# Running the first round of each final solve on rounded fp32r operands through a third chain record

A Trainium2 kernel in raw Bass, reviewed for correctness before it was run.

## The reference

~~~python
import numpy as np
import jax
import jax.numpy as jnp
def _softmax(x, axis=-1):
    return jax.nn.softmax(x, axis=axis)
def _gelu(x):
    return jax.nn.gelu(x, approximate=True)
def _silu(x):
    return jax.nn.silu(x)
def _sigmoid(x):
    return jax.nn.sigmoid(x)
def _layernorm(x, axis=-1, eps=1e-05):
    m = jnp.mean(x, axis=axis, keepdims=True)
    v = jnp.var(x, axis=axis, keepdims=True)
    return (x - m) / jnp.sqrt(v + eps)
def _scatter_add(tgt, idx, src, axis=0):
    return tgt.at[idx].add(src)
def _segment_sum(src, seg, n):
    return jax.ops.segment_sum(src, seg, n)
kernel_name = 'mk_macaron_d1_jaxref_r8_1c05da'
def setup_inputs(seed: int=0):
    np.random.seed(seed)
    _w = jnp.asarray
    def _L0_attn_setup():
        import jax, jax.numpy as jnp
        import numpy as np
        LR = 0.001
        def _mlp(params, h):
            W1, b1, W2, b2 = params
            return jax.nn.silu(h @ W1 + b1) @ W2 + b2
        key = jax.random.key(seed)
        ks = jax.random.split(key, 6)
        B, S, D = (8, 256, 128)
        sc = 1.0 / np.sqrt(D)
        x = jax.random.normal(ks[0], (B, S, D), dtype=jnp.float32)
        W_Q = jax.random.normal(ks[1], (D, D), dtype=jnp.float32) * sc
        W_KV = jax.random.normal(ks[2], (D, 2 * D), dtype=jnp.float32) * sc
        W1 = jax.random.normal(ks[3], (D, D), dtype=jnp.float32) * sc
        b1 = jnp.zeros((D,), dtype=jnp.float32)
        W2 = jax.random.normal(ks[4], (D, D), dtype=jnp.float32) * sc
        b2 = jnp.zeros((D,), dtype=jnp.float32)
        return {'x': x, 'W_Q': W_Q, 'W_KV': W_KV, 'W1': W1, 'b1': b1, 'W2': W2, 'b2': b2}
    _L0_attn_in = _L0_attn_setup()
    def _L0_ffn_setup():
        import jax, jax.numpy as jnp
        import numpy as np
        TOP_K = 2
        def _mlp(x, w_fc, w_proj):
            return jnp.square(jax.nn.relu(x @ w_fc.T)) @ w_proj.T
        key = jax.random.key(seed)
        ks = jax.random.split(key, 6)
        B, S, D, E = (4, 256, 128, 8)
        d_ff = 4 * D
        x = jax.random.normal(ks[0], (B, S, D), dtype=jnp.float32)
        router_w = jax.random.normal(ks[1], (E, D), dtype=jnp.float32) * 0.02
        w_fc = jax.random.normal(ks[2], (E, d_ff, D), dtype=jnp.float32) * 0.02
        w_proj = jax.random.normal(ks[3], (E, D, d_ff), dtype=jnp.float32) * 0.02
        shared_fc = jax.random.normal(ks[4], (d_ff, D), dtype=jnp.float32) * 0.02
        shared_proj = jax.random.normal(ks[5], (D, d_ff), dtype=jnp.float32) * 0.02
        return {'x': x, 'router_w': router_w, 'w_fc': w_fc, 'w_proj': w_proj, 'shared_fc': shared_fc, 'shared_proj': shared_proj}
    _L0_ffn_in = _L0_ffn_setup()
    _d = {'L0_attn_x': _L0_attn_in['x'], 'L0_attn_W_Q': _L0_attn_in['W_Q'], 'L0_attn_W_KV': _L0_attn_in['W_KV'], 'L0_attn_W1': _L0_attn_in['W1'], 'L0_attn_b1': _L0_attn_in['b1'], 'L0_attn_W2': _L0_attn_in['W2'], 'L0_attn_b2': _L0_attn_in['b2'], 'L0_ffn_router_w': _L0_ffn_in['router_w'], 'L0_ffn_w_fc': _L0_ffn_in['w_fc'], 'L0_ffn_w_proj': _L0_ffn_in['w_proj'], 'L0_ffn_shared_fc': _L0_ffn_in['shared_fc'], 'L0_ffn_shared_proj': _L0_ffn_in['shared_proj']}
    _x0 = _d['L0_attn_x']
    _d['L0_attn_x'] = jax.random.normal(jax.random.fold_in(jax.random.key(seed), 1), (2, 1024, 128), dtype=_x0.dtype)
    del _x0
    return _d
def reference(L0_attn_x, L0_attn_W_Q, L0_attn_W_KV, L0_attn_W1, L0_attn_b1, L0_attn_W2, L0_attn_b2, L0_ffn_router_w, L0_ffn_w_fc, L0_ffn_w_proj, L0_ffn_shared_fc, L0_ffn_shared_proj):
    def _L0_attn_ref(x, W_Q, W_KV, W1, b1, W2, b2):
        import jax, jax.numpy as jnp
        import numpy as np
        LR = 0.001
        def _mlp(params, h):
            W1, b1, W2, b2 = params
            return jax.nn.silu(h @ W1 + b1) @ W2 + b2
        kv = x @ W_KV
        k, v = jnp.split(kv, 2, axis=-1)
        k = jnp.swapaxes(k, 0, 1)
        v = jnp.swapaxes(v, 0, 1)
        def loss_fn(params, k_t, v_t):
            return jnp.mean((_mlp(params, k_t) - v_t) ** 2)
        def step(params, kvt):
            k_t, v_t = kvt
            g = jax.grad(loss_fn)(params, k_t, v_t)
            new_params = tuple((p - LR * gp for p, gp in zip(params, g)))
            return (new_params, None)
        params, _ = jax.lax.scan(step, (W1, b1, W2, b2), (k, v))
        q = x @ W_Q
        return _mlp(params, q)
    def _L0_ffn_ref(x, router_w, w_fc, w_proj, shared_fc, shared_proj):
        import jax, jax.numpy as jnp
        import numpy as np
        TOP_K = 2
        def _mlp(x, w_fc, w_proj):
            return jnp.square(jax.nn.relu(x @ w_fc.T)) @ w_proj.T
        B, S, D = x.shape
        E = router_w.shape[0]
        T = B * S
        flat = x.reshape(T, D)
        logits = flat @ router_w.T
        probs = jax.nn.softmax(logits.astype(jnp.float32), axis=-1)
        topk_p, topk_i = jax.lax.top_k(probs, TOP_K)
        topk_w = (topk_p / jnp.maximum(topk_p.sum(-1, keepdims=True), 1e-09)).astype(flat.dtype)
        combine = jnp.zeros((T, E), dtype=flat.dtype)
        combine = combine.at[jnp.arange(T)[:, None], topk_i].add(topk_w)
        out = jnp.zeros_like(flat)
        for e in range(E):
            out = out + _mlp(flat, w_fc[e], w_proj[e]) * combine[:, e:e + 1]
        out = out + _mlp(flat, shared_fc, shared_proj)
        return out.reshape(B, S, D)
    x = L0_attn_x
    x = x + 0.5 * _L0_ffn_ref(_layernorm(x, axis=-1), L0_ffn_router_w, L0_ffn_w_fc, L0_ffn_w_proj, L0_ffn_shared_fc, L0_ffn_shared_proj)
    x = x + _L0_attn_ref(_layernorm(x, axis=-1), L0_attn_W_Q, L0_attn_W_KV, L0_attn_W1, L0_attn_b1, L0_attn_W2, L0_attn_b2)
    x = x + 0.5 * _L0_ffn_ref(_layernorm(x, axis=-1), L0_ffn_router_w, L0_ffn_w_fc, L0_ffn_w_proj, L0_ffn_shared_fc, L0_ffn_shared_proj)
    return x
_drawn_inputs = setup_inputs
def setup_inputs(seed=0):
    import zlib
    import numpy as np
    out = dict(_drawn_inputs(seed))
    spreads = {'L0_attn_b1': (0.0, 0.1), 'L0_attn_b2': (0.0, 0.1)}
    factors = {'L0_attn_W_KV': 4.576,
     'L0_ffn_router_w': 3.979,
     'L0_ffn_w_fc': 3.785,
     'L0_ffn_w_proj': 3.454}
    for name, (base, spread) in spreads.items():
        noise = np.random.default_rng([zlib.crc32(name.encode()), seed]).standard_normal(out[name].shape)
        drawn = base * np.exp(spread * noise) if base else spread * noise
        out[name] = jnp.asarray(drawn.astype(out[name].dtype))
    for name, factor in factors.items():
        out[name] = (out[name] * factor).astype(out[name].dtype)
    return out
~~~

## The kernel before

This version passed the check below.

Parts that the change does not touch are left out, as marked.

~~~python
from contextlib import ExitStack
from dataclasses import dataclass, field
from typing import Any
import concourse.bass as bass
from concourse import mybir
ALU = mybir.AluOpType
ACT = mybir.ActivationFunctionType
AX = mybir.AxisListType
F32 = mybir.dt.float32
F32R = mybir.dt.float32r
I32 = mybir.dt.int32
U32 = mybir.dt.uint32
P = 128
B = 2
S = 1024
T = B * S
STEPS = P // B
NBLK = T // P
GRP = 4
NG = NBLK // GRP
COLS = GRP * P
E = 8
TOPK = 2
FJ = 4
F = FJ * P
NS = NBLK
NT = T * TOPK // P + E - 1
NTILES = NS + NT
NQ = (NT + GRP - 1) // GRP
ROW = P + 2
PAD_ROW = 1 << 20
PER_WORD = 8
NWORDS = (NT + PER_WORD - 1) // PER_WORD
YBUFS = 4
NLOADS = 3
AHEAD = 3
ROUNDS = 3
FIRST_AHEAD = 4
STAGE = max(NT * ROW + TOPK * T, 4 * T + 2 * COLS)
KEY_PARTS = 5
XLOADS = 2
LN_BANK = (3, 4, 5, 7)
TOL = 3e-5
LR = 1e-3
GRAD = LR * 2.0 / (B * P)
EPS = 1e-5
@dataclass
class Chain:
    h_bank: Any
    y_bank: Any
    d_bank: Any
    t_bank: Any
    k: Any
    kk: Any
    a: Any
    th: Any
    rows: Any
    e: Any
    ed: Any
# ... lines 60 to 96 left out
def mk_macaron(nc, x, wq, wkv, w1, b1, w2, w2t, b2, router, experts, out):
    with ExitStack() as ctx:
        def sb(name, shape, dt=F32):
            return ctx.enter_context(nc.sbuf_tensor(name, shape, dt))
        def psum(name):
            return ctx.enter_context(nc.psum_tensor(name, [P, 512], F32))
        def sem(name):
            return ctx.enter_context(nc.semaphore(name))
# ... lines 105 to 164 left out
        lnT_hi, lnT_lo = rounded[:, 0, :], rounded[:, 1, :]
        k_r = rounded[:, 0, :]
        kk_r = rounded[:, 1, :].rearrange("p (b d) -> p b d", d=P)
        tileT = sb("tileT", [P, 2, COLS])
        relu = sb("relu", [P, 2, F])
# ... lines 170 to 174 left out
        k_rows = stage[:, 2 * T:3 * T].rearrange("p (b d) -> p b d", d=P)
        kk = stage[:, 3 * T:4 * T].rearrange("p (b d) -> p b d", d=P)
        query_w1 = wkv_sb[:, 0:P]
        tiles = stage[:, 0:NT * ROW].rearrange("p (t c) -> p t c", c=ROW)
        y_rows = stage[:, NT * ROW:NT * ROW + TOPK * T].rearrange("p (k n) -> p k n", k=TOPK)
        q_out = stage[:, 4 * T:4 * T + 2 * COLS].rearrange("p (b n) -> p b n", n=COLS)
        ahead_ed = sb("ahead_ed", [P, 3, 2, P], F32R)
        ahead_a, ahead_e, ahead_w1, ahead_w2 = (
            sb(n, [P, P], F32R) for n in ("ahead_a", "ahead_e", "ahead_w1", "ahead_w2"))
        ahead_aa, ahead_ee = (sb(n, [P, 3, P], F32R) for n in ("ahead_aa", "ahead_ee"))
        ahead_w2t = sb("ahead_w2t", [P, P], F32R)
        ahead_rows = sb("ahead_rows", [P, P + 2], F32R)
        ahead_th, ahead_u, ahead_slope, last_a, last_e, last_th, last_u, last_slope = (
            sq[:, n // FJ, n % FJ * P:(n % FJ + 1) * P] for n in range(8))
        ahead_b1, ahead_b1_half, ahead_b2 = (sb(n, [P, 1]) for n in ("ahead_b1", "ahead_b1_half", "ahead_b2"))
        last_rows = sb("last_rows", [P, P + 2])
        last_ed = sb("last_ed", [P, 3, 2, P])
        last_aa, last_ee = (sb(n, [P, 2, P]) for n in ("last_aa", "last_ee"))
        b1_half = sb("b1_half", [P, 1])
        gap, gap_sq, new_sq = (relu[:, n // 2, n % 2 * 2 * P:(n % 2 + 1) * 2 * P].rearrange("p (a d) -> p a d", d=P)
                               for n in range(3))
        squares = y_out
        slots_dram = [nc.dram_tensor(f"slots_dram{f}", (NT * P, ROW), F32) for f in range(2)]
        y_dram = nc.dram_tensor("y_dram", (TOPK * T, P), F32)
        norms = sb("norms", [P, 4])
        nrm = sb("nrm", [1, 4])
        good = sb("good", [1, 2])
        n_good = sb("n_good", [1, 1])
        flag = sb("flag", [1, 1], I32)
        x_in = [sem(f"x_in{h}") for h in range(XLOADS)]
        weights_in = sem("weights_in")
        consts_made = sem("consts_made")
# ... lines 207 to 265 left out
        ahead_upd2 = sem("ahead_upd2")
        params_done = sem("params_done")
        gap_made = sem("gap_made")
        gap_squared = sem("gap_squared")
# ... lines 270 to 296 left out
        def chain_sems(name):
            return {n: sem(f"{name}_{n}") for n in (
                "h_done", "a_done", "th_done", "y_done", "t_done", "aa_mm", "aa_done", "rows_done", "e_done",
                "u_done", "slope_done", "da_done", "ee_mm", "ee_done", "et_done", "erows_done", "d_done")}
        krow_now, slope = last_ee[:, 0, :], last_ee[:, 1, :]
        v_now, sg = last_aa[:, 0, :], last_aa[:, 1, :]
        a_t, a_rows, e_t, ed_rows = last_a, last_rows[:, 0:P], last_e, last_ed
        slope_u, slope_rows = last_u, last_slope
        ahead = Chain(bank[0], bank[1], bank[2], bank[3], k_r, kk_r, ahead_a[:], ahead_th[:], ahead_rows, ahead_e[:],
                      ahead_ed, ahead_aa, ahead_ee, ahead_u[:], ahead_slope[:], ahead_w1[:], ahead_w2[:],
                      ahead_w2t[:], ahead_b1[:], ahead_b1_half[:], ahead_b2[:], **chain_sems("ahead"))
        final = Chain(bank[4], bank[5], bank[6], bank[7], k_t, kk, last_a[:], last_th[:], last_rows, last_e[:],
                      last_ed, last_aa, last_ee, last_u[:], last_slope[:], w1_sb[:], w2_sb[:],
                      w2t_sb[:], b1_sb[:], b1_half[:], b2_sb[:], **chain_sems("final"))
        def dve_link(dve, ins, at):
            at[0] += 1
            ins.then_inc(dve_step, 1)
            dve.wait_ge(dve_step, at[0])
        def silu_rest(dst, pre, bias, gate):
            return nc.vector.scalar_tensor_tensor(dst, pre, bias, gate, ALU.add, ALU.mult)
        def col(block):
            return bass.ds(block * P, P)
        def rsqrt(dve, at, n):
            X, Y, Z = rs_x[:, 0:n], rs_y[:, 0:n], rs_t[:, 0:n]
            dve_link(dve, nc.vector.tensor_scalar(Z.bitcast(I32), X.bitcast(I32), 1, None, ALU.logical_shift_right), at)
            dve_link(dve, nc.vector.tensor_scalar(Y.bitcast(I32), Z.bitcast(I32), -1.0, float(0x5F3759DF),
                                                  ALU.mult, ALU.add), at)
# ... lines 324 to 327 left out
        def norm_stats(dve, at, g):
# ... lines 329 to 331 left out
            last.then_inc(dve_step, 1)
            return at[0]
        def norm_moments(dve, at, g, stats_there):
            dve.wait_ge(dve_step, stats_there)
# ... lines 336 to 339 left out
        def norm_scale(dve, at):
            dve.wait_ge(dve_step, at[0])
            dve_link(dve, nc.vector.tensor_scalar(rs_x[:, 0:NBLK], mv[:, :, 1], EPS, None, ALU.add), at)
            rsqrt(dve, at, NBLK)
        def normalise(dve, at):
# ... lines 345 to 403 left out
        def add_out_rows(dve, g):
            dve.wait_ge(out_rows_done, g + 1)
            r = res[:].rearrange("p b d -> p (b d)")[:, g * COLS:(g + 1) * COLS]
            return nc.vector.tensor_tensor(r, r, bank[5][:], ALU.add).then_inc(res_done, 1)
        def tiles_of_buf(n):
            return (NT - n + YBUFS - 1) // YBUFS
# ... lines 410 to 473 left out
        def pe_tiles(pe, f):
            n0, r0, g0 = f * NTILES, f * NT, f * NG
            def shared_fc(i):
# ... lines 477 to 486 left out
                nc.tensor.matmul(wide, w_hi, lnT_lo[:, cols], start=False, stop=False)
                nc.tensor.matmul(wide, w_lo, lnT_hi[:, cols], start=False, stop=True).then_inc(fc_done, 1)
            def shared_project(i):
                g, j = i // FJ, i % FJ
# ... lines 491 to 632 left out
        def pe_key_part(pe, part, g):
# ... lines 634 to 643 left out
            elif part == 1:
# ... lines 645 to 647 left out
                nc.tensor.matmul(bank[5][:], wkv_sb[:, 0:P], ln_t[:, cols], start=True, stop=True)\
                  .then_inc(k_mm_done, 1)
            elif part == 2:
                if g:
                    pe.wait_ge(vcol_done, g)
                nc.tensor.matmul(bank[6][:], wkv_sb[:, P:2 * P], ln_t[:, cols], start=True, stop=True)\
                  .then_inc(v_mm_done, 1)
            elif part == 3:
                pe.wait_ge(kcol_done, g + 1)
                if g:
# ... lines 658 to 660 left out
                last.then_inc(kT_done, 1)
            else:
                pe.wait_ge(kcol_done, g + 1)
                for b in range(GRP):
# ... lines 665 to 667 left out
        def act_key_part(act, part, g):
            cols = slice(g * COLS, (g + 1) * COLS)
            if g == NG:
                return
            if part == 0:
                act.wait_ge(lnT_done, NG + g + 1)
                nc.scalar.copy(ln_t[:, cols], bank[4][:]).then_inc(lnT_copied, 1)
            elif part == 1:
                act.wait_ge(k_mm_done, g + 1)
                nc.scalar.copy(k_t[:, cols], bank[5][:]).then_inc(kcol_done, 1)
            elif part == 3:
                act.wait_ge(kT_done, g + 1)
                nc.scalar.copy(k_rows[:, g * GRP:(g + 1) * GRP, :].rearrange("p b d -> p (b d)"),
                               bank[7][:]).then_inc(krows_copied, 1)
        def dve_key_part(dve, part, g):
            if g == NG:
                return
            if part == 2:
                dve.wait_ge(v_mm_done, g + 1)
                nc.vector.tensor_copy(v_t[:, g * COLS:(g + 1) * COLS], bank[6][:]).then_inc(vcol_done, 1)
            elif part == 4:
                dve.wait_ge(kk_mm_done, g + 1)
                nc.vector.scalar_tensor_tensor(
                    kk[:, g * GRP:(g + 1) * GRP, :], bank[5][:].rearrange("p (b d) -> p b d", d=P), 1.0,
                    kmask[:].rearrange("p b t -> p (b t)").unsqueeze(1).to_broadcast([P, GRP, P]), ALU.add,
                    ALU.mult).then_inc(kk_done, 1)
        def pool_key_part(pool, part, g):
            if g == NG:
                return
            if part == 1:
                pool.wait_ge(kcol_done, g + 1)
                nc.gpsimd.tensor_copy(k_r[:, g * COLS:(g + 1) * COLS], k_t[:, g * COLS:(g + 1) * COLS])\
                  .then_inc(kr_done, 1)
            elif part == 4:
                pool.wait_ge(kk_done, g + 1)
                nc.gpsimd.tensor_copy(kk_r[:, g * GRP:(g + 1) * GRP, :], kk[:, g * GRP:(g + 1) * GRP, :])\
                  .then_inc(kkr_done, 1)
        START_PARAMS = ("b1_half", "ahead_w1", "ahead_b1_half", "ahead_b1", "ahead_w2", "ahead_b2", "ahead_w2t")
        PARAMS = ("w1", "b1_half", "b1", "ahead_w1", "ahead_b1_half", "ahead_b1", "w2", "b2", "ahead_w2", "ahead_b2",
                  "w2t", "ahead_w2t")
        AHEAD_PARAMS = tuple(name for name in PARAMS if name.startswith("ahead"))
        FINAL_PARAMS = tuple(name for name in PARAMS if not name.startswith("ahead"))
        def params_at(turn, name):
            if turn < 0:
                return START_PARAMS.index(name) + 1
            if turn == 0:
                return len(START_PARAMS) + AHEAD_PARAMS.index(name) + 1
            n = len(START_PARAMS) + len(AHEAD_PARAMS) + (turn - 1) * len(PARAMS)
            if turn == NBLK - 1:
                return n + FINAL_PARAMS.index(name) + 1
            return n + PARAMS.index(name) + 1
        def first_steps():
            steps = []
            for i in range(FIRST_AHEAD):
                to = 2 if i == FIRST_AHEAD - 1 else i % 2
                steps.append(Step(ahead, i, i, 0, to, steps[-1] if steps else None))
            return steps
        def turn_steps(turn):
            n = FIRST_AHEAD + AHEAD * turn
            earlier = Step(ahead, n - 1, n - 1, turn, 2)
            late, early = [], []
            for r in range(ROUNDS):
                late.append(Step(final, ROUNDS * turn + r, (ROUNDS - 1) * turn + r, turn, r,
                                 late[-1] if r else earlier, r < ROUNDS - 1))
                early.append(Step(ahead, n + r, n + r, turn + 1, r, early[-1] if r else None))
            return late, early if turn < NBLK - 1 else []
        def as_kind(step, ap):
            return ap.bitcast(F32) if step.chain is final and step.old.chain is ahead else ap
        def pe_h(pe, step, turn):
            x, old = step.chain, step.old
            k_now = x.k[:, col(step.block)]
            if step.m:
                pe.wait_ge(x.aa_done, step.m)
            if old is None or old.chain is not x:
                if x is final:
                    pe.wait_ge(old.chain.d_done, old.n + 1)
                    mm(x.h_bank, as_kind(step, old.chain.ed[:, old.to, 1, :]), x.kk[:, step.block, :], stop=False)
                if x is ahead or turn:
                    pe.wait_ge(params_done, params_at(turn, "ahead_w1" if x is ahead else "w1"))
                mm(x.h_bank, x.w1, k_now, start=x is ahead).then_inc(x.h_done, 1)
            else:
                mm(x.h_bank, x.w1, k_now, stop=False)
                pe.wait_ge(x.d_done, old.n + 1)
                mm(x.h_bank, x.ed[:, old.to, 1, :], x.kk[:, step.block, :], start=False).then_inc(x.h_done, 1)
        def pe_y(pe, step, turn):
            x, old = step.chain, step.old
            fresh = old is None or old.chain is not x
            if step.m:
                pe.wait_ge(x.ee_done, step.m)
            if old is not None:
                pe.wait_ge(old.chain.erows_done, old.n + 1)
                if fresh:
                    pe.wait_ge(old.chain.aa_done, old.m + 1)
                mm(x.y_bank, as_kind(step, old.chain.ed[:, old.to, 0, :]), as_kind(step, old.chain.aa[:, old.to, :]),
                   stop=False)
            pe.wait_ge(x.a_done, step.n + 1)
            if fresh and (x is ahead or turn):
                pe.wait_ge(params_done, params_at(turn, "ahead_w2" if x is ahead else "w2"))
            mm(x.y_bank, x.w2, x.a, start=old is None).then_inc(x.y_done, 1)
            if fresh and (x is ahead or turn):
                pe.wait_ge(params_done, params_at(turn, "ahead_w2t" if x is ahead else "w2t"))
            if step.n:
                pe.wait_ge(x.erows_done, step.n)
            nc.tensor.transpose(x.t_bank[:, 0:P], x.a.bitcast(F32), ident[:])
            pe.wait_ge(x.th_done, step.n + 1)
            nc.tensor.transpose(x.t_bank[:, P:2 * P], x.th, ident[:]).then_inc(x.t_done, 1)
            if step.products:
                mm(x.h_bank, x.a, x.a).then_inc(x.aa_mm, 1)
        def pe_da(pe, step):
            x, old = step.chain, step.old
            if old is not None:
                pe.wait_ge(x.rows_done, step.n + 1)
                pe.wait_ge(old.chain.ee_done, old.m + 1)
                mm(x.d_bank, as_kind(step, old.chain.ee[:, old.to, :]), x.rows[:, 0:P], stop=False)
            pe.wait_ge(x.e_done, step.n + 1)
            mm(x.d_bank, x.e, x.w2t, start=old is None).then_inc(x.da_done, 1)
        def pe_products(pe, step):
            x = step.chain
            if step.products:
                mm(x.y_bank, x.e, x.e).then_inc(x.ee_mm, 1)
            pe.wait_ge(x.rows_done, step.n + 1)
            pe.wait_ge(x.u_done, step.n + 1)
            nc.tensor.transpose(x.t_bank[:, 2 * P:3 * P], x.e.bitcast(F32), ident[:]).then_inc(x.et_done, 1)
        def pe_update1(pe, step, done):
            x = step.chain
            d_now = x.ed[:, step.to, 1, :]
            pe.wait_ge(x.d_done, step.n + 1)
            mm(x.d_bank, k_rows[:, step.block, :], d_now.bitcast(F32))
            nc.tensor.matmul(x.d_bank[:, P:P + 2], d_now, x.rows[:, P:P + 2], start=True, stop=True).then_inc(done, 1)
        def pe_update2(pe, step, done):
            x = step.chain
            e_now = x.ed[:, step.to, 0, :]
            pe.wait_ge(x.erows_done, step.n + 1)
            mm(x.t_bank, x.rows[:, 0:P], e_now)
            nc.tensor.matmul(x.t_bank[:, P:2 * P + 2], e_now, x.rows[:], start=True, stop=True).then_inc(done, 1)
        def act_silu(act, step, turn):
            x = step.chain
            act.wait_ge(x.h_done, step.n + 1)
            if step.old is None or step.old.chain is not x:
                if x is final and turn == 0:
                    act.wait_ge(params_done, params_at(-1, "b1_half"))
                else:
                    act.wait_ge(params_done, params_at(turn, "ahead_b1" if x is ahead else "b1"))
            nc.scalar.activation(x.a, x.h_bank[:, 0:P], ACT.Silu, bias=x.b1).then_inc(x.a_done, 1)
            nc.scalar.activation(x.th, x.h_bank[:, 0:P], ACT.Tanh, bias=x.b1_half, scale=0.5).then_inc(x.th_done, 1)
        def act_rows(act, step):
            x = step.chain
            act.wait_ge(x.t_done, step.n + 1)
            nc.scalar.copy(x.rows[:, 0:P], x.t_bank[:, 0:P]).then_inc(x.rows_done, 1)
        def act_erows(act, step, turn):
            x = step.chain
            act.wait_ge(x.et_done, step.n + 1)
            if x is final and turn:
                if step.to == ROUNDS - 2:
                    act.wait_ge(gap_made, turn)
                elif step.to == ROUNDS - 1:
                    act.wait_ge(new_squared, turn + 1)
            nc.scalar.copy(x.ed[:, step.to, 0, :], x.t_bank[:, 2 * P:3 * P]).then_inc(x.erows_done, 1)
        def dve_e(dve, step, turn):
            x = step.chain
            dve.wait_ge(x.y_done, step.n + 1)
            if step.old is None or step.old.chain is not x:
                if x is ahead or turn:
                    dve.wait_ge(params_done, params_at(turn, "ahead_b2" if x is ahead else "b2"))
            nc.vector.scalar_tensor_tensor(x.e, x.y_bank[:, 0:P], x.b2, v_t[:, col(step.block)], ALU.add,
                                           ALU.subtract).then_inc(x.e_done, 1)
            if step.products:
                dve.wait_ge(x.aa_mm, step.m + 1)
                nc.vector.scalar_tensor_tensor(x.aa[:, step.to, :], x.h_bank[:, 0:P], 1.0, mask, ALU.add,
                                               ALU.mult).then_inc(x.aa_done, 1)
            dve.wait_ge(x.rows_done, step.n + 1)
            nc.vector.scalar_tensor_tensor(x.u, x.rows[:, 0:P].bitcast(F32), 1.0, x.t_bank[:, P:2 * P], ALU.subtract,
                                           ALU.mult).then_inc(x.u_done, 1)
        def dve_d(dve, step):
            x = step.chain
            dve.wait_ge(x.da_done, step.n + 1)
            dve.wait_ge(x.slope_done, step.n + 1)
            nc.vector.scalar_tensor_tensor(x.ed[:, step.to, 1, :], x.slope, 1.0, x.d_bank[:, 0:P], ALU.subtract,
                                           ALU.mult).then_inc(x.d_done, 1)
        def dve_ee(dve, step):
            x = step.chain
            if step.products:
                dve.wait_ge(x.ee_mm, step.m + 1)
                nc.vector.tensor_tensor(x.ee[:, step.to, :], x.y_bank[:, 0:P], mask, ALU.mult).then_inc(x.ee_done, 1)
        def pool_slope(pool, step):
            x = step.chain
            pool.wait_ge(x.u_done, step.n + 1)
            nc.gpsimd.tensor_tensor(x.slope, x.u, x.rows[:, 0:P].bitcast(F32), ALU.subtract).then_inc(x.slope_done, 1)
        QY_BANK = (4, 6, 7, 0)
        def mm(out_bank, lhs_t, rhs, start=True, stop=True):
            return nc.tensor.matmul(out_bank[:, 0:P], lhs_t, rhs, start=start, stop=stop)
        mask = nmask[:].rearrange("p b t -> p (b t)")
        block = ctx.enter_context(nc.Block())
        @block.sync
        def _(sp):
            for h in range(XLOADS):
# ... lines 864 to 870 left out
            def fill(f):
                sp.dma_start(slots_dram[f].ap().rearrange("(t p) c -> p t c", p=P),
                             pad[:].unsqueeze(1).to_broadcast([P, NT, ROW])).then_inc(filled, 16)
            sp.wait_ge(consts_made, 2)
# ... lines 875 to 882 left out
            def sp_tiles(f):
                sp.wait_ge(scattered, 16 * TOPK * NBLK * (f + 1))
                by_slot = slots_dram[f].ap().rearrange("(t p) c -> p t c", p=P)
                for q in range(NQ):
                    t = slice(q * GRP, min((q + 1) * GRP, NT))
# ... lines 888 to 900 left out
        def _(pool):
# ... lines 902 to 943 left out
            def pool_tiles(f):
                pool.wait_ge(filled, 16 * (f + 1))
                pool.wait_ge(slots_done, f + 1)
                for k in range(TOPK):
                    for b in range(NBLK):
# ... lines 949 to 954 left out
                        nc.gpsimd.indirect_dma_start(slots_dram[f].ap(),
                                                     bass.IndirectOffsetOnAxis(slots[:, n:n + 1], 0),
                                                     rows[:, k, b, :], None, bounds_check=slot_limit,
                                                     oob_is_err=False).then_inc(scattered, 16)
                for t in range(NT):
                    pool.wait_ge(y_made, f * NT + t + 1)
                    nc.gpsimd.indirect_dma_start(y_dram.ap(),
                                                 bass.IndirectOffsetOnAxis(tiles[:, t, P:P + 1].bitcast(U32), 0),
                                                 y_out[:, t % YBUFS, :], None, bounds_check=row_limit,
                                                 oob_is_err=False).then_inc(y_stored[t % YBUFS], 16)
            pool_tiles(0)
            pool_key_part(pool, 1, 0)
# ... lines 967 to 988 left out
            for turn in range(NBLK):
                late, early = turn_steps(turn)
                between = [square_gap, add_gap, square_new, add_new] if turn else []
                for r in range(ROUNDS):
# ... lines 993 to 996 left out
                    between = between[2:]
                pool.wait_ge(final.erows_done, ROUNDS * (turn + 1))
                pool.wait_ge(final.d_done, ROUNDS * (turn + 1))
                nc.gpsimd.tensor_tensor(gap, new, last_ed[:, ROUNDS - 2], ALU.subtract).then_inc(gap_made, 1)
            for part in (square_gap, add_gap, square_new, add_new):
                part(NBLK)
            pool_tiles(1)
        @block.scalar
        def _(act):
# ... lines 1006 to 1027 left out
            for turn in range(NBLK):
                late, early = turn_steps(turn)
                for r in range(ROUNDS):
# ... lines 1031 to 1036 left out
                    if early:
                        act_rows(act, early[r])
                    act_erows(act, late[r], turn)
                if early:
                    act_erows(act, early[-1], turn)
# ... lines 1042 to 1076 left out
            store_out(act, 1)
        @block.vector
        def _(dve):
            at = [0]
            dve.sem_inc(s_params, 1)
            def update(params, signal):
                for w, sums, count in params:
                    dve.wait_ge(s_upd, count)
                    nc.vector.tensor_tensor(w, w, sums, ALU.subtract).then_inc(signal, 1)
            def start_params():
                nc.vector.tensor_scalar(b1_half[:], b1_sb[:], 0.5, None, ALU.mult).then_inc(params_done, 1)
                nc.vector.tensor_copy(ahead_w1[:], w1_sb[:]).then_inc(params_done, 1)
                nc.vector.tensor_scalar(ahead_b1_half[:], b1_sb[:], 0.5, None, ALU.mult).then_inc(params_done, 1)
                nc.vector.tensor_copy(ahead_b1[:], b1_sb[:]).then_inc(params_done, 1)
                nc.vector.tensor_copy(ahead_w2[:], w2_sb[:]).then_inc(params_done, 1)
                nc.vector.tensor_copy(ahead_b2[:], b2_sb[:]).then_inc(params_done, 1)
                nc.vector.tensor_copy(ahead_w2t[:], w2t_sb[:]).then_inc(params_done, 1)
            def moved_by(dst, sums, rate, src):
                nc.vector.scalar_tensor_tensor(dst, sums, rate, src, ALU.mult, ALU.add).then_inc(params_done, 1)
            def update_params(turn, more):
                f, a = final, ahead
                if turn >= 0:
                    dve.wait_ge(upd1_done, turn + 1)
                    moved_by(f.w1, f.d_bank[:, 0:P], 0.5 * GRAD, f.w1)
                    moved_by(f.b1_half, f.d_bank[:, P:P + 1], 0.25 * GRAD, f.b1_half)
                    moved_by(f.b1, f.d_bank[:, P:P + 1], 0.5 * GRAD, f.b1)
                if more:
                    dve.wait_ge(ahead_upd1, turn + 2)
                    if turn >= 0:
                        dve.wait_ge(params_done, params_at(turn + 1, "b1"))
                    moved_by(a.w1, a.d_bank[:, 0:P], 0.5 * GRAD, f.w1)
                    moved_by(a.b1_half, a.d_bank[:, P:P + 1], 0.25 * GRAD, f.b1_half)
                    moved_by(a.b1, a.d_bank[:, P:P + 1], 0.5 * GRAD, f.b1)
                if turn >= 0:
                    dve.wait_ge(upd2_done, turn + 1)
                    moved_by(f.w2, f.t_bank[:, 0:P], -GRAD, f.w2)
                    moved_by(f.b2, f.t_bank[:, 2 * P:2 * P + 1], -GRAD, f.b2)
                if more:
                    dve.wait_ge(ahead_upd2, turn + 2)
                    if turn >= 0:
                        dve.wait_ge(params_done, params_at(turn + 1, "b2"))
                    moved_by(a.w2, a.t_bank[:, 0:P], -GRAD, f.w2)
                    moved_by(a.b2, a.t_bank[:, 2 * P:2 * P + 1], -GRAD, f.b2)
                if turn >= 0:
                    moved_by(f.w2t, f.t_bank[:, P:2 * P], -GRAD, f.w2t)
                if more:
                    if turn >= 0:
                        dve.wait_ge(params_done, params_at(turn + 1, "w2t"))
                    moved_by(a.w2t, a.t_bank[:, P:2 * P], -GRAD, f.w2t)
            def layer_norm():
                for g in range(NG):
                    dve.wait_ge(x_in[g * XLOADS // NG], 16 * B)
                    if g:
                        norm_moments(dve, at, g - 1, stats_there)
                    stats_there = norm_stats(dve, at, g)
                norm_moments(dve, at, NG - 1, stats_there)
                norm_scale(dve, at)
# ... lines 1134 to 1143 left out
            def tiles_of(f):
# ... lines 1145 to 1156 left out
                def weights_copied(t):
                    if f == 0 and t == 0:
                        dve.wait_ge(w_in[2], 16)
                    nc.vector.tensor_copy(tile_w[:, t % 2, :].rearrange("p (a c) -> p a c", a=1),
                                          fc_w[:, experts[t], :]).then_inc(tile_w_copied, 1)
                for i in range(NTILES):
# ... lines 1163 to 1165 left out
                    if NS - 2 <= i < NTILES - 2:
                        weights_copied(i + 2 - NS)
                    if i >= FJ + 1 and (i - FJ - 1) % FJ == 0 and i <= NS + 1:
                        add_shared((i - FJ - 1) // FJ)
            def add_routed(f, then_stats):
                r = res[:].rearrange("p b d -> p (b d)")
                dve.wait_ge(shared_added, (f + 1) * NG)
                for n in range(NG + 1):
# ... lines 1174 to 1177 left out
                    if n:
# ... lines 1179 to 1181 left out
                        if then_stats:
                            dve.wait_ge(res_done, n)
                            stats_there = norm_stats(dve, at, n - 1)
                return stats_there if then_stats else None
            dve.wait_ge(router_sum, 1)
            nc.vector.scalar_tensor_tensor(router_c[:], bank[6][:, 0:E], -1.0 / P, router_sb[:], ALU.mult, ALU.add)\
# ... lines 1188 to 1212 left out
            for turn in range(NBLK):
                late, early = turn_steps(turn)
                for r in range(ROUNDS):
                    dve_e(dve, late[r], turn)
                    if early:
                        dve_e(dve, early[r], turn)
                    dve_d(dve, late[r])
                    dve_ee(dve, late[r])
                    if early:
                        dve_d(dve, early[r])
                        dve_ee(dve, early[r])
                update_params(turn, turn < NBLK - 2)
            dve.wait_ge(gap_done, 2 * NBLK)
            nc.vector.tensor_reduce(norms[:], squares[:], AX.X, ALU.add).then_inc(norms_done, 1)
            dve.wait_ge(total_done, 1)
            dve_link(dve, nc.vector.tensor_copy(nrm[:], bank[7][0:1, 0:4]), at)
            dve_link(dve, nc.vector.scalar_tensor_tensor(good[:], nrm[:, 0:2], TOL * TOL, nrm[:, 2:4],
                                                         ALU.mult, ALU.is_ge), at)
            dve_link(dve, nc.vector.tensor_tensor(n_good[:], good[:, 0:1], good[:, 1:2], ALU.mult), at)
            dve.wait_ge(params_done, len(START_PARAMS) + len(AHEAD_PARAMS) + (NBLK - 2) * len(PARAMS)
                        + 2 * len(FINAL_PARAMS))
            nc.vector.tensor_copy(flag[:], n_good[:]).then_inc(flag_done, 1)
            dve.wait_ge(flag_done, 1)
            ok = dve.value_load(flag[0:1, 0:1], min_val=0, max_val=1)
            with dve.If(ok == 0):
                dve.wait_ge(params_in, 16 * 12)
                with dve.Fori(0, NBLK) as c:
                    with dve.Fori(0, STEPS) as t:
                        n = c * STEPS + t
                        own = rowmask[:, bass.ds(t, 1)]
                        dve.wait_ge(s_params, 5 * n + 1)
                        nc.vector.tensor_scalar(v_now[:], v_t[:, col(c)], b2_sb[:], GRAD, ALU.subtract,
                                                ALU.mult).then_inc(s_step, 1)
                        dve.wait_ge(s_step, 3 * n + 1)
                        dve.wait_ge(s_sg, n + 1)
                        silu_rest(a_t[:], bank[0][:, 0:P], b1_sb[:], sg[:]).then_inc(s_a, 1)
                        dve.wait_ge(s_y, n + 1)
                        nc.vector.scalar_tensor_tensor(e_t[:], bank[1][:, 0:P], GRAD, v_now[:], ALU.mult,
                                                       ALU.subtract).then_inc(s_e, 1)
                        dve.wait_ge(s_a, n + 1)
# ... lines 1253 to 1256 left out
                        dve.wait_ge(s_eT, n + 1)
                        nc.vector.tensor_scalar(ed_rows[:, 0, 0, :], bank[6][:, 0:P], own, None,
                                                ALU.mult).then_inc(s_ed, 1)
                        dve.wait_ge(s_da, n + 1)
# ... lines 1261 to 1263 left out
                        dve.wait_ge(s_step, 3 * n + 3)
                        nc.vector.tensor_scalar(ed_rows[:, 0, 1, :], ed_rows[:, 1, 1, :], own, None,
                                                ALU.mult).then_inc(s_ed, 1)
                        update(((w2_sb[:], bank[3][:, 0:P], n + 2), (w2t_sb[:], bank[4][:, 0:P], n + 2),
                                (b2_sb[:], bank[6][:, 0:1], n + 2), (w1_sb[:], bank[0][:, 0:P], n + 2),
                                (b1_sb[:], bank[5][:, 0:1], n + 2)), s_params)
                dve.wait_ge(s_params, 5 * S + 1)
# ... lines 1271 to 1280 left out
            tiles_of(1)
            add_routed(1, False)
        @block.tensor
        def _(pe):
            pe.sem_inc(s_upd, 1)
# ... lines 1286 to 1327 left out
            for turn in range(NBLK):
                late, early = turn_steps(turn)
                for r in range(ROUNDS):
                    pe_h(pe, late[r], turn)
                    if early:
                        if r:
                            pe_products(pe, early[r - 1])
                        elif early[0].block % GRP == 0:
                            pe.wait_ge(kr_done, early[0].block // GRP + 1)
                            pe.wait_ge(kkr_done, early[0].block // GRP + 1)
                        pe_h(pe, early[r], turn)
                    pe_y(pe, late[r], turn)
# ... lines 1340 to 1359 left out
            with pe.If(ok == 0):
                pe.wait_ge(params_in, 16 * 12)
                with pe.Fori(0, NBLK) as c:
                    with pe.Fori(0, STEPS) as t:
                        pe.wait_ge(s_know, c + 1)
                        n = c * STEPS + t
                        pe.wait_ge(s_params, 5 * n + 1)
                        mm(bank[0], w1_sb[:], k_t[:, col(c)]).then_inc(s_h, 1)
                        pe.wait_ge(s_a, n + 1)
                        mm(bank[1], w2_sb[:], a_t[:]).then_inc(s_y, 1)
                        nc.tensor.transpose(bank[5][:, 0:P], a_t[:], ident[:]).then_inc(s_aT, 1)
                        pe.wait_ge(s_e, n + 1)
                        mm(bank[2], e_t[:], w2t_sb[:]).then_inc(s_da, 1)
                        nc.tensor.transpose(bank[6][:, 0:P], e_t[:], ident[:]).then_inc(s_eT, 1)
                        pe.wait_ge(s_slope, n + 1)
# ... lines 1375 to 1384 left out
            pe.wait_ge(wqT_copied, 1)
            mm(bank[4], wq_sb[:], w1_sb[:]).then_inc(qw1_done, 1)
            pe_keep_busy(1)
            pe.wait_ge(qw1_copied, 1)
# ... lines 1389 to 1391 left out
            for g in range(NG):
                pe.wait_ge(qa_done, g + 1)
                nc.tensor.matmul(bank[QY_BANK[g]][:], w2_sb[:], q_hid[g], start=True, stop=True).then_inc(qy_done, 1)
                if g:
                    pe_out_rows(pe, g - 1)
# ... lines 1397 to 1407 left out
def kernel(**inputs):
# ... lines 1409 to 1429 left out
    args = {n: nc.dram_tensor(n, v.shape, mybir.dt.from_np(v.dtype), kind="ExternalInput").ap()
            for n, v in arrays.items()}
    out = nc.dram_tensor("out", (B, S, P), F32, kind="ExternalOutput").ap()
# ... lines 1433 to 1436 left out
~~~

## The change

Each turn solves a block of online-training steps in three final rounds, all of them on full fp32 operands. The change runs the first round through a new chain `mid`, which shares the PSUM banks, semaphores and biases of `final` but has its own fp32r activations, errors, products and weight copies. The last two rounds stay in fp32 and read the first round's results through a bitcast. The vector engine keeps `mid_w1`, `mid_w2` and `mid_w2t` up to date beside the fp32 weights, and the parameter counts and waits are extended to match.

~~~diff
--- before.py
+++ after.py
@@ -1,6 +1,6 @@
 from contextlib import ExitStack
-from dataclasses import dataclass, field
+from dataclasses import dataclass, replace
 from typing import Any
 import concourse.bass as bass
 from concourse import mybir
 ALU = mybir.AluOpType
@@ -190,8 +190,13 @@
         last_rows = sb("last_rows", [P, P + 2])
         last_ed = sb("last_ed", [P, 3, 2, P])
         last_aa, last_ee = (sb(n, [P, 2, P]) for n in ("last_aa", "last_ee"))
         b1_half = sb("b1_half", [P, 1])
+        mid_a, mid_e, mid_w1, mid_w2, mid_w2t = (
+            sb(n, [P, P], F32R) for n in ("mid_a", "mid_e", "mid_w1", "mid_w2", "mid_w2t"))
+        mid_ed = sb("mid_ed", [P, 1, 2, P], F32R)
+        mid_aa, mid_ee = (sb(n, [P, 1, P], F32R) for n in ("mid_aa", "mid_ee"))
+        mid_rows = sb("mid_rows", [P, P], F32R)
         gap, gap_sq, new_sq = (relu[:, n // 2, n % 2 * 2 * P:(n % 2 + 1) * 2 * P].rearrange("p (a d) -> p a d", d=P)
                                for n in range(3))
         squares = y_out
         slots_dram = [nc.dram_tensor(f"slots_dram{f}", (NT * P, ROW), F32) for f in range(2)]
@@ -307,8 +312,10 @@
                       ahead_w2t[:], ahead_b1[:], ahead_b1_half[:], ahead_b2[:], **chain_sems("ahead"))
         final = Chain(bank[4], bank[5], bank[6], bank[7], k_t, kk, last_a[:], last_th[:], last_rows, last_e[:],
                       last_ed, last_aa, last_ee, last_u[:], last_slope[:], w1_sb[:], w2_sb[:],
                       w2t_sb[:], b1_sb[:], b1_half[:], b2_sb[:], **chain_sems("final"))
+        mid = replace(final, k=k_r, kk=kk_r, a=mid_a[:], rows=mid_rows, e=mid_e[:], ed=mid_ed, aa=mid_aa, ee=mid_ee,
+                      w1=mid_w1[:], w2=mid_w2[:], w2t=mid_w2t[:])
         def dve_link(dve, ins, at):
             at[0] += 1
             ins.then_inc(dve_step, 1)
             dve.wait_ge(dve_step, at[0])
@@ -701,11 +708,13 @@
             elif part == 4:
                 pool.wait_ge(kk_done, g + 1)
                 nc.gpsimd.tensor_copy(kk_r[:, g * GRP:(g + 1) * GRP, :], kk[:, g * GRP:(g + 1) * GRP, :])\
                   .then_inc(kkr_done, 1)
-        START_PARAMS = ("b1_half", "ahead_w1", "ahead_b1_half", "ahead_b1", "ahead_w2", "ahead_b2", "ahead_w2t")
-        PARAMS = ("w1", "b1_half", "b1", "ahead_w1", "ahead_b1_half", "ahead_b1", "w2", "b2", "ahead_w2", "ahead_b2",
-                  "w2t", "ahead_w2t")
+        START_PARAMS = ("b1_half", "ahead_w1", "ahead_b1_half", "ahead_b1", "ahead_w2", "ahead_b2", "ahead_w2t",
+                        "mid_w1", "mid_w2", "mid_w2t")
+        PARAMS = ("mid_w1", "w1", "b1_half", "b1", "ahead_w1", "ahead_b1_half", "ahead_b1", "mid_w2", "w2", "b2",
+                  "ahead_w2", "ahead_b2", "mid_w2t", "w2t", "ahead_w2t")
+        LAST_PARAMS = ("w1", "b1_half", "b1", "w2", "b2", "w2t")
         AHEAD_PARAMS = tuple(name for name in PARAMS if name.startswith("ahead"))
         FINAL_PARAMS = tuple(name for name in PARAMS if not name.startswith("ahead"))
         def params_at(turn, name):
             if turn < 0:
@@ -726,33 +735,41 @@
             n = FIRST_AHEAD + AHEAD * turn
             earlier = Step(ahead, n - 1, n - 1, turn, 2)
             late, early = [], []
             for r in range(ROUNDS):
-                late.append(Step(final, ROUNDS * turn + r, (ROUNDS - 1) * turn + r, turn, r,
+                late.append(Step(final if r else mid, ROUNDS * turn + r, (ROUNDS - 1) * turn + r, turn, r,
                                  late[-1] if r else earlier, r < ROUNDS - 1))
                 early.append(Step(ahead, n + r, n + r, turn + 1, r, early[-1] if r else None))
             return late, early if turn < NBLK - 1 else []
         def as_kind(step, ap):
-            return ap.bitcast(F32) if step.chain is final and step.old.chain is ahead else ap
+            return ap.bitcast(F32) if step.chain is final and step.old.chain is not final else ap
+        def is_fresh(step):
+            return step.old is None or (step.old.chain is ahead) != (step.chain is ahead)
+        def param_of(step, name):
+            return ("ahead_" if step.chain is ahead else "mid_" if step.chain is mid else "") + name
+        def params_for(step, turn, name):
+            return params_at(-1 if step.chain is mid and turn == 0 else turn, param_of(step, name))
         def pe_h(pe, step, turn):
             x, old = step.chain, step.old
             k_now = x.k[:, col(step.block)]
             if step.m:
                 pe.wait_ge(x.aa_done, step.m)
-            if old is None or old.chain is not x:
-                if x is final:
+            if is_fresh(step):
+                if x is mid:
                     pe.wait_ge(old.chain.d_done, old.n + 1)
-                    mm(x.h_bank, as_kind(step, old.chain.ed[:, old.to, 1, :]), x.kk[:, step.block, :], stop=False)
-                if x is ahead or turn:
-                    pe.wait_ge(params_done, params_at(turn, "ahead_w1" if x is ahead else "w1"))
+                    mm(x.h_bank, old.chain.ed[:, old.to, 1, :], x.kk[:, step.block, :], stop=False)
+                pe.wait_ge(params_done, params_for(step, turn, "w1"))
                 mm(x.h_bank, x.w1, k_now, start=x is ahead).then_inc(x.h_done, 1)
             else:
+                if old.chain is mid and turn:
+                    pe.wait_ge(params_done, params_at(turn, "w1"))
                 mm(x.h_bank, x.w1, k_now, stop=False)
                 pe.wait_ge(x.d_done, old.n + 1)
-                mm(x.h_bank, x.ed[:, old.to, 1, :], x.kk[:, step.block, :], start=False).then_inc(x.h_done, 1)
+                mm(x.h_bank, as_kind(step, old.chain.ed[:, old.to, 1, :]), x.kk[:, step.block, :], start=False)\
+                  .then_inc(x.h_done, 1)
         def pe_y(pe, step, turn):
             x, old = step.chain, step.old
-            fresh = old is None or old.chain is not x
+            fresh = is_fresh(step)
             if step.m:
                 pe.wait_ge(x.ee_done, step.m)
             if old is not None:
                 pe.wait_ge(old.chain.erows_done, old.n + 1)
@@ -760,13 +777,17 @@
                     pe.wait_ge(old.chain.aa_done, old.m + 1)
                 mm(x.y_bank, as_kind(step, old.chain.ed[:, old.to, 0, :]), as_kind(step, old.chain.aa[:, old.to, :]),
                    stop=False)
             pe.wait_ge(x.a_done, step.n + 1)
-            if fresh and (x is ahead or turn):
-                pe.wait_ge(params_done, params_at(turn, "ahead_w2" if x is ahead else "w2"))
+            if fresh:
+                pe.wait_ge(params_done, params_for(step, turn, "w2"))
+            elif old.chain is mid and turn:
+                pe.wait_ge(params_done, params_at(turn, "w2"))
             mm(x.y_bank, x.w2, x.a, start=old is None).then_inc(x.y_done, 1)
-            if fresh and (x is ahead or turn):
-                pe.wait_ge(params_done, params_at(turn, "ahead_w2t" if x is ahead else "w2t"))
+            if fresh:
+                pe.wait_ge(params_done, params_for(step, turn, "w2t"))
+            elif old.chain is mid and turn:
+                pe.wait_ge(params_done, params_at(turn, "w2t"))
             if step.n:
                 pe.wait_ge(x.erows_done, step.n)
             nc.tensor.transpose(x.t_bank[:, 0:P], x.a.bitcast(F32), ident[:])
             pe.wait_ge(x.th_done, step.n + 1)
@@ -802,10 +823,10 @@
             nc.tensor.matmul(x.t_bank[:, P:2 * P + 2], e_now, x.rows[:], start=True, stop=True).then_inc(done, 1)
         def act_silu(act, step, turn):
             x = step.chain
             act.wait_ge(x.h_done, step.n + 1)
-            if step.old is None or step.old.chain is not x:
-                if x is final and turn == 0:
+            if is_fresh(step):
+                if x is mid and turn == 0:
                     act.wait_ge(params_done, params_at(-1, "b1_half"))
                 else:
                     act.wait_ge(params_done, params_at(turn, "ahead_b1" if x is ahead else "b1"))
             nc.scalar.activation(x.a, x.h_bank[:, 0:P], ACT.Silu, bias=x.b1).then_inc(x.a_done, 1)
@@ -825,11 +846,10 @@
             nc.scalar.copy(x.ed[:, step.to, 0, :], x.t_bank[:, 2 * P:3 * P]).then_inc(x.erows_done, 1)
         def dve_e(dve, step, turn):
             x = step.chain
             dve.wait_ge(x.y_done, step.n + 1)
-            if step.old is None or step.old.chain is not x:
-                if x is ahead or turn:
-                    dve.wait_ge(params_done, params_at(turn, "ahead_b2" if x is ahead else "b2"))
+            if is_fresh(step) and (x is ahead or turn):
+                dve.wait_ge(params_done, params_at(turn, "ahead_b2" if x is ahead else "b2"))
             nc.vector.scalar_tensor_tensor(x.e, x.y_bank[:, 0:P], x.b2, v_t[:, col(step.block)], ALU.add,
                                            ALU.subtract).then_inc(x.e_done, 1)
             if step.products:
                 dve.wait_ge(x.aa_mm, step.m + 1)
@@ -1090,14 +1110,18 @@
                 nc.vector.tensor_copy(ahead_b1[:], b1_sb[:]).then_inc(params_done, 1)
                 nc.vector.tensor_copy(ahead_w2[:], w2_sb[:]).then_inc(params_done, 1)
                 nc.vector.tensor_copy(ahead_b2[:], b2_sb[:]).then_inc(params_done, 1)
                 nc.vector.tensor_copy(ahead_w2t[:], w2t_sb[:]).then_inc(params_done, 1)
+                for rounded_w, w in ((mid_w1, w1_sb), (mid_w2, w2_sb), (mid_w2t, w2t_sb)):
+                    nc.vector.tensor_copy(rounded_w[:], w[:]).then_inc(params_done, 1)
             def moved_by(dst, sums, rate, src):
                 nc.vector.scalar_tensor_tensor(dst, sums, rate, src, ALU.mult, ALU.add).then_inc(params_done, 1)
             def update_params(turn, more):
                 f, a = final, ahead
                 if turn >= 0:
                     dve.wait_ge(upd1_done, turn + 1)
+                    if turn < NBLK - 1:
+                        moved_by(mid.w1, f.d_bank[:, 0:P], 0.5 * GRAD, f.w1)
                     moved_by(f.w1, f.d_bank[:, 0:P], 0.5 * GRAD, f.w1)
                     moved_by(f.b1_half, f.d_bank[:, P:P + 1], 0.25 * GRAD, f.b1_half)
                     moved_by(f.b1, f.d_bank[:, P:P + 1], 0.5 * GRAD, f.b1)
                 if more:
@@ -1108,8 +1132,10 @@
                     moved_by(a.b1_half, a.d_bank[:, P:P + 1], 0.25 * GRAD, f.b1_half)
                     moved_by(a.b1, a.d_bank[:, P:P + 1], 0.5 * GRAD, f.b1)
                 if turn >= 0:
                     dve.wait_ge(upd2_done, turn + 1)
+                    if turn < NBLK - 1:
+                        moved_by(mid.w2, f.t_bank[:, 0:P], -GRAD, f.w2)
                     moved_by(f.w2, f.t_bank[:, 0:P], -GRAD, f.w2)
                     moved_by(f.b2, f.t_bank[:, 2 * P:2 * P + 1], -GRAD, f.b2)
                 if more:
                     dve.wait_ge(ahead_upd2, turn + 2)
@@ -1117,8 +1143,10 @@
                         dve.wait_ge(params_done, params_at(turn + 1, "b2"))
                     moved_by(a.w2, a.t_bank[:, 0:P], -GRAD, f.w2)
                     moved_by(a.b2, a.t_bank[:, 2 * P:2 * P + 1], -GRAD, f.b2)
                 if turn >= 0:
+                    if turn < NBLK - 1:
+                        moved_by(mid.w2t, f.t_bank[:, P:2 * P], -GRAD, f.w2t)
                     moved_by(f.w2t, f.t_bank[:, P:2 * P], -GRAD, f.w2t)
                 if more:
                     if turn >= 0:
                         dve.wait_ge(params_done, params_at(turn + 1, "w2t"))
@@ -1229,9 +1257,9 @@
             dve_link(dve, nc.vector.scalar_tensor_tensor(good[:], nrm[:, 0:2], TOL * TOL, nrm[:, 2:4],
                                                          ALU.mult, ALU.is_ge), at)
             dve_link(dve, nc.vector.tensor_tensor(n_good[:], good[:, 0:1], good[:, 1:2], ALU.mult), at)
             dve.wait_ge(params_done, len(START_PARAMS) + len(AHEAD_PARAMS) + (NBLK - 2) * len(PARAMS)
-                        + 2 * len(FINAL_PARAMS))
+                        + len(FINAL_PARAMS) + len(LAST_PARAMS))
             nc.vector.tensor_copy(flag[:], n_good[:]).then_inc(flag_done, 1)
             dve.wait_ge(flag_done, 1)
             ok = dve.value_load(flag[0:1, 0:1], min_val=0, max_val=1)
             with dve.If(ok == 0):
~~~

## The check

The check is the build for the chip, then a run in the instruction-level simulator with its race detector on. The run must end, and the outputs must be finite and agree with the reference within bounds. The ways it can end:

A. it passes
B. a data race: two accesses to the same memory (SBUF, PSUM or DRAM) that nothing orders, a PSUM bank conflict among them
C. a semaphore race: a wait that different increments can meet, or an increment or clear that is not ordered with a wait and can change what the wait sees
D. deadlock or hang: instructions wait on each other for ever, whether the build finds the cycle, the simulator stops, or the run times out
E. NaN or inf turns up in an output or on the way
F. wrong values: finite, but they differ from the reference by more than the check allows
G. a read of memory that was never written or still holds another tile's data, or an access out of bounds
H. the build refuses the kernel: no space, an operand or instruction that the hardware rules do not allow, or a check of the builder such as low-precision accumulation
I. the chip stops the program with an error

## The review, before the run

**Parameter counts.** `START_PARAMS` has 10 names and `start_params` makes 10 increments in that order. `AHEAD_PARAMS` has 6, `PARAMS` 15, `FINAL_PARAMS` 9 and `LAST_PARAMS` 6. `update_params` emits 6 for turn -1, 15 for each of turns 0 to 14 - 1, 9 for turn 14 and 6 for turn 15. The total is 10 + 6 + 14·15 + 9 + 6 = 241, which is the new wait before `flag`. Emission order matches `PARAMS`. Only the vector engine increments `params_done`, in order. Turn 0 of `mid` waits on the start copies through `params_for`. No wait is out of reach.

**Shared semaphores.** `replace(final, ...)` keeps `final`'s semaphores, and late steps still number 3·turn + r and 2·turn + r. `is_fresh` is true for `late[0]` and false for `late[1]`, as needed. The `gap_made` and `new_squared` waits apply only to rounds 1 and 2, which stay in `final`.

**Shapes and dtypes.** `mid` only sees `to` = 0, so the size-1 axes of `mid_ed`, `mid_aa` and `mid_ee` suffice. `mid_rows` needs no ones columns, because the update matmuls run on `late[-1]`. `as_kind` bitcasts every `mid` operand read by `final`, so no matmul mixes fp32 and fp32r.

**Buffer reuse.** `mid_a`, `mid_e`, `mid_rows` and the product tiles are rewritten one turn later, after `h_done`, `y_done`, `t_done` or `da_done` from later PE work. `k_r` and `kk_r` for block `turn` were awaited when `ahead` processed that block. `late[1]` waits for `w1`, `w2` and `w2t` before reading the fp32 weights.

**PSUM banks read by the updates.** `moved_by` reads `f.d_bank` (bank 6) and `f.t_bank` (bank 7).

- Bank 6 is safe. PE first writes it again in `pe_da` after `e_done`, and `dve_e` waits for `params_at(turn, "b2")`, which follows every bank 6 read.
- Bank 7 is the place that deserves the least trust. Its last reader is `moved_by(f.w2t, f.t_bank[:, P:2 * P], -GRAD, f.w2t)`. Before the change, PE waited for `"w2t"` in `pe_y` ahead of its transposes. That wait protected the weight and also released the bank.
- Now `late[0]` waits for `params_for(step, turn, "w2t")`, which is `mid_w2t`. The order is `"mid_w2t", "w2t", "ahead_w2t"`. At turn 1, `mid_w2t` is count 10 + 6 + 13 = 29 and `w2t` is 30.
- At 29, PE may issue `transpose(x.t_bank[:, 0:P], ...)` while the vector engine is only starting its last read of bank 7. The next transpose writes `t_bank[:, P:2 * P]`, exactly the columns being read.

Other waits were searched for an edge that closes this. `a_done` and `th_done` come from ScalarE, which waited only for `b1`. `erows_done` of step n is from the previous turn. `pe_h(early[0])` waits only for `ahead_w1`. The wait for `ahead_w2t` belongs to `pe_y` of the early step, later in PE order. `late[1]`'s wait for `w2t` is later still. Nothing orders the two accesses, on every turn from 1 to 15.

The overlap is also likely in time. PE reaches this wait after one silu, while the vector engine has a long run of updates to finish. The Trainium skill's PSUM page says that a TensorE write and a VectorE read of one bank and quadrant at once is a collision, even at disjoint columns.

**Rest.** About 5 KiB more SBUF per partition is needed; free space is not visible. The dropped `field` import matters only if unseen lines use it. Two fp32 rounds after the rounded one should keep the numerics.

Chances: A 8%, B 82%, C 2%, D 2%, E 1%, F 2%, G 1%, H 2%, I 0%.

Forecast: B

## The result

The version failed with a data race.

~~~text
PsumBankConflict: PSUM bank conflict (core 0): PE WRITE(bank7) and the earlier DVE READ(bank7) both use PSUM bank 7, partitions 0-31, and nothing orders them: the earlier instruction is DVE instruction #357 and engine PE is only synchronized with DVE instructions through #356. Two engines may not access one 2048-byte PSUM bank within the same 32-partition quadrant at the same time, reads included and whether or not their bytes overlap (here partitions 0-127 on DVE and 0-127 on PE): the bank is one single-ported RAM per partition and the hardware does not arbitrate. On trn2 the NEFF runs to completion and NRT reports TRAINIUM_NC_ERROR_TYPE_PSUM_COLLISION (NRT_EXEC_COMPLETED_WITH_ERR, code 1004), a colliding read can return corrupted data and a colliding Activation or DVE write is mostly dropped; measured for every pairing of a PE write, an Activation read or write and a DVE read or write in one block, clean across quadrants and across banks. Order the two with a semaphore wait, or put them on different banks. (neuron-cc's scheduler fences such pairs, in a pass concourse does not run; Tile serializes the accesses to each PSUM bank.)
Prior Instruction I-3547 : DVE TensorScalarPtr out=[dt.float32@w2t_sb_set:[[128, 128], [1, 128]]] in=[dt.float32@bank7_set+128:[[512, 128], [1, 128]], -0.0000078125, dt.float32@w2t_sb_set:[[128, 128], [1, 128]]] op0=AluOpType.mult reverse0=False op1=AluOpType.add reverse1=False apply_transpose=False is_tensor_scalar_addr=False is_scalar_tensor_tensor=True is_tensor_tensor_scan=False negate_second_output=False  update:S[params_done]++1
Current Instruction I-8118 :  PE Matmult wait:S[final_erows_done]>=3 out=[dt.float32@bank7_set:[[512, 128], [1, 128]]] in=[dt.float32@ident_set:[[128, 128], [1, 128]], dt.float32@mid_a_set:[[128, 128], [1, 128]]] start_tensor_calc=True stop_tensor_calc=True is_transpose=True tile_size=(128, 128) tile_position=(0, 0) 
~~~

## The repair

A later version passed the same check. Against the failing version:

~~~diff
--- before.py
+++ after.py
@@ -741,18 +741,20 @@
                 early.append(Step(ahead, n + r, n + r, turn + 1, r, early[-1] if r else None))
             return late, early if turn < NBLK - 1 else []
         def as_kind(step, ap):
             return ap.bitcast(F32) if step.chain is final and step.old.chain is not final else ap
         def is_fresh(step):
             return step.old is None or (step.old.chain is ahead) != (step.chain is ahead)
         def param_of(step, name):
             return ("ahead_" if step.chain is ahead else "mid_" if step.chain is mid else "") + name
         def params_for(step, turn, name):
+            if step.chain is mid and turn and name == "w2t":
+                return params_at(turn, "w2t")
             return params_at(-1 if step.chain is mid and turn == 0 else turn, param_of(step, name))
         def pe_h(pe, step, turn):
             x, old = step.chain, step.old
             k_now = x.k[:, col(step.block)]
             if step.m:
                 pe.wait_ge(x.aa_done, step.m)
             if is_fresh(step):
                 if x is mid:
                     pe.wait_ge(old.chain.d_done, old.n + 1)
~~~

## Why

**The fault.** PE's wait for the vector engine's `"w2t"` update had been doing two jobs, and the change kept only one of them. In `update_params` the last reader of the final chain's transpose bank (`t_bank`, bank 7) is `moved_by(f.w2t, f.t_bank[:, P:2 * P], -GRAD, f.w2t)`. The change put `moved_by(mid.w2t, f.t_bank[:, P:2 * P], -GRAD, f.w2t)` directly before it. Both read bank 7, and each increments `params_done` once when it completes.

Before the change, `pe_y` for the first late step of turns 1 and up waited for `"w2t"` just ahead of its transposes. That wait made the fp32 weight ready and also told PE that the last read of bank 7 was over. Now `late[0]` belongs to `mid`, and `params_for(step, turn, "w2t")` resolves to `mid_w2t`. That guards the rounded weight, but it is one increment short of the bank's last reader.

**The numbers.** The PE instruction in the message waits on `S[final_erows_done]>=3`. `pe_y` waits there for `step.n`, and `late[0]` has `step.n` = 3·turn, so this is turn 1. `START_PARAMS` and `AHEAD_PARAMS` give 10 + 6 = 16. In `PARAMS`, `mid_w2t` has index 12 and `w2t` index 13, so their counts are 29 and 30.

**The order of events.**
1. The vector engine finishes the `mid_w2t` update and `params_done` reaches 29.
2. PE passes its wait at 29. Its next wait is `erows_done` at 3, which is ScalarE work from turn 0 and says nothing of the updates.
3. PE may now issue `nc.tensor.transpose(x.t_bank[:, 0:P], x.a.bitcast(F32), ident[:])` into bank 7.
4. The vector engine may still be reading bank 7 for `w2t`.

The message agrees. The earlier access is DVE #357, which writes `w2t_sb` from `bank7_set+128`. PE is synchronized only through #356, the adjacent `mid_w2t` update by code order. The transpose writes columns 0 to 127 and the read covers 128 to 255, so no bytes overlap in this pair. The conflict is over the bank. The waits for `w2t` by `late[1]` and for `ahead_w2t` by the early step come later in PE's program.

**The repair.** The two added lines in `params_for` return `params_at(turn, "w2t")` when the chain is `mid`, the turn is not 0 and the name is `"w2t"`. At turn 1 the wait becomes 30, which #357 itself raises on completion. One engine produces the counts in order, so 30 also covers `mid_w2t` and the rounded weight stays protected. At turn 15 the wait is 226 + 9 = 235, which is exactly what has been emitted by the end of turn 14, so it can be met. Turn 0 rightly keeps the start count, because `update_params(-1, ...)` reads only the ahead chain's banks.

This is a cure: a real semaphore edge now stands between the read and the write. It makes `late[0]` wait for one more vector update. The diff contains nothing else.

**Not settled.** The checker names one pair, at turn 1. By the code the same gap stands on every turn from 1 to 15, but no run shows the later ones.

## On a chip

Yes, it could do harm on a chip: the Trainium skill's PSUM page says that a TensorE write and a VectorE read of one bank and quadrant at the same time raise `PSUM_COLLISION` (status 1004), even at disjoint columns, and that colliding reads mostly return wrong data, which here would go into `w2t_sb`. The code lets PE start while that read may still be running. Whether the two meet in time on a chip was not run.

## The review in hindsight

The review was right and named the exact pair. The deciding step was to ask what the old `"w2t"` wait had released besides the weight, and then to count `mid_w2t` at 29 and `w2t` at 30 with both updates reading bank 7. It then closed off the other waits one by one before concluding that "Nothing orders the two accesses". The tool's #356 and #357 are that gap of one.

One step is wrong although its conclusion holds. The review says of bank 6 that "PE first writes it again in `pe_da` after `e_done`". For a step with an `old`, `pe_da` issues `mm(x.d_bank, ...)` after `rows_done` and `ee_done`, ahead of the `e_done` wait. Bank 6 is safe for another reason. `rows_done` of this step follows `t_done` from `pe_y`, and `pe_y` has already waited for `mid_w2` (count 24 at turn 1), past the last bank 6 read at count 20.

The remark that the overlap is "likely in time" was not measured, and the verdict did not need it.

## What to carry to other kernels

When a wait is retargeted to a different event, list everything the old event implied, including which PSUM bank it showed to be free, and check each item against the new count. When an extra reader of a bank is inserted into an ordered run of updates, the next writer of that bank must wait for the last reader as well; a wait for an earlier update in the run does not cover it. Judge PSUM by bank and quadrant: here the conflicting read and write touched disjoint columns.
